# Cross-attention query projection moved to plain fp32, with the max and q work rescheduled over the steps

A Trainium2 kernel in raw Bass, reviewed for correctness before it was run.

## The reference

~~~python
import numpy as np
import jax
import jax.numpy as jnp
def _softmax(x, axis=-1):
    return jax.nn.softmax(x, axis=axis)
def _gelu(x):
    return jax.nn.gelu(x, approximate=True)
def _silu(x):
    return jax.nn.silu(x)
def _sigmoid(x):
    return jax.nn.sigmoid(x)
def _layernorm(x, axis=-1, eps=1e-05):
    m = jnp.mean(x, axis=axis, keepdims=True)
    v = jnp.var(x, axis=axis, keepdims=True)
    return (x - m) / jnp.sqrt(v + eps)
def _scatter_add(tgt, idx, src, axis=0):
    return tgt.at[idx].add(src)
def _segment_sum(src, seg, n):
    return jax.ops.segment_sum(src, seg, n)
kernel_name = 'mk_decoder_preln_d1_seqx_r8_279111'
def setup_inputs(seed: int=0):
    np.random.seed(seed)
    _w = jnp.asarray
    def _rec_inputs():
        import jax
        import jax.numpy as jnp
        _rk = jax.random.key(seed)
        x = 7.22e-05 + 1 * jax.random.normal(jax.random.fold_in(_rk, 1), (16, 100, 128), jnp.float32)
        _lenS = 100 - jax.random.randint(jax.random.fold_in(_rk, 7), (16,), 0, max(1, 100 // 4) + 1, jnp.int32)
        _lenS2 = 1444 - jax.random.randint(jax.random.fold_in(_rk, 8), (16,), 0, max(1, 1444 // 4) + 1, jnp.int32)
        _ctx_768P = jax.random.normal(jax.random.fold_in(_rk, 11), (16, 16, 96), jnp.float32)
        _ctx_768c = jax.random.dirichlet(jax.random.fold_in(_rk, 511), 0.3 * jnp.ones((16,), jnp.float32), (16, 1444))
        _ctx_768t = jnp.einsum('bsk,bkd->bsd', _ctx_768c, _ctx_768P)
        _ctx_768t = _ctx_768t * jax.lax.rsqrt(jnp.mean(jnp.square(_ctx_768t)) + 1e-12) * 0.953939
        ctx_768 = 2.09791e-05 + 1.00001 * (_ctx_768t + 0.3 * jax.random.normal(jax.random.fold_in(_rk, 611), (16, 1444, 96), jnp.float32))
        return (x, ctx_768)
    x, ctx_768 = _rec_inputs()
    def _L0_attn_setup():
        import jax, jax.numpy as jnp
        import numpy as np
        B, M, D = (4, 256, 128)
        def _rope_tables(m, d):
            i = jnp.arange(d // 2, dtype=jnp.float32)
            phi = jnp.power(10000.0, -2.0 * (i - 1.0) / d)
            pos = jnp.arange(m, dtype=jnp.float32)
            ang = pos[:, None] * phi[None, :]
            return (jnp.cos(ang), jnp.sin(ang))
        def _apply_rope(t, cos, sin):
            te = t[..., 0::2]
            to = t[..., 1::2]
            oe = te * cos + to * sin
            oo = -te * sin + to * cos
            return jnp.stack([oe, oo], axis=-1).reshape(t.shape)
        key = jax.random.key(seed)
        k1, k2, k3, k4 = jax.random.split(key, 4)
        x = jax.random.normal(k1, (B, M, D), dtype=jnp.float32)
        scale = 0.02
        wq = jax.random.normal(k2, (D, D), dtype=jnp.float32) * scale
        wk = jax.random.normal(k3, (D, D), dtype=jnp.float32) * scale
        wv = jax.random.normal(k4, (D, D), dtype=jnp.float32) * scale
        return {'x': x, 'wq': wq, 'wk': wk, 'wv': wv}
    _L0_attn_all = _L0_attn_setup()
    _L0_attn_in = {k: v for k, v in _L0_attn_all.items() if k in ('wq', 'wk', 'wv')}
    del _L0_attn_all
    def _L0_xattn_setup():
        import jax, jax.numpy as jnp
        import numpy as np
        HEADS = 16
        DIM_HEAD = 64
        key = jax.random.key(seed)
        ks = jax.random.split(key, 7)
        B, Nq, Dq = (4, 256, 128)
        Nk, Dc = (128, 96)
        inner = HEADS * DIM_HEAD
        sq = 1.0 / np.sqrt(Dq)
        sc = 1.0 / np.sqrt(Dc)
        si = 1.0 / np.sqrt(inner)
        return {'x': jax.random.normal(ks[0], (B, Nq, Dq), dtype=jnp.float32), 'context': jax.random.normal(ks[1], (B, Nk, Dc), dtype=jnp.float32), 'Wq': jax.random.normal(ks[2], (Dq, inner), dtype=jnp.float32) * sq, 'Wk': jax.random.normal(ks[3], (Dc, inner), dtype=jnp.float32) * sc, 'Wv': jax.random.normal(ks[4], (Dc, inner), dtype=jnp.float32) * sc, 'Wo': jax.random.normal(ks[5], (inner, Dq), dtype=jnp.float32) * si, 'bo': jax.random.normal(ks[6], (Dq,), dtype=jnp.float32) * 0.01}
    _L0_xattn_all = _L0_xattn_setup()
    _L0_xattn_in = {k: v for k, v in _L0_xattn_all.items() if k in ('Wq', 'Wk', 'Wv', 'Wo', 'bo')}
    del _L0_xattn_all
    def _L0_ffn_setup():
        import jax, jax.numpy as jnp
        import numpy as np
        B, S, D_IN, D_OUT = (16, 512, 128, 128)
        ACT_BITS = 8
        QB = float(2 ** (ACT_BITS - 1) - 1)
        key = jax.random.key(seed)
        k1, k2, k3 = jax.random.split(key, 3)
        x = jax.random.normal(k1, (B, S, D_IN), dtype=jnp.float32)
        ternary_weight = jax.random.randint(k2, (D_OUT, D_IN), 0, 3, dtype=jnp.int32)
        bias = jax.random.normal(k3, (D_OUT,), dtype=jnp.float32)
        act_scale = (jnp.max(jnp.abs(x)) / QB).astype(jnp.float32)
        return {'x': x, 'ternary_weight': ternary_weight, 'bias': bias, 'act_scale': act_scale}
    _L0_ffn_all = _L0_ffn_setup()
    _L0_ffn_in = {k: v for k, v in _L0_ffn_all.items() if k in ('ternary_weight', 'bias', 'act_scale')}
    del _L0_ffn_all
    return {'x': x, 'ctx_768': ctx_768, 'L0_attn_wq': _L0_attn_in['wq'], 'L0_attn_wk': _L0_attn_in['wk'], 'L0_attn_wv': _L0_attn_in['wv'], 'L0_xattn_Wq': _L0_xattn_in['Wq'], 'L0_xattn_Wk': _L0_xattn_in['Wk'], 'L0_xattn_Wv': _L0_xattn_in['Wv'], 'L0_xattn_Wo': _L0_xattn_in['Wo'], 'L0_xattn_bo': _L0_xattn_in['bo'], 'L0_ffn_ternary_weight': _L0_ffn_in['ternary_weight'], 'L0_ffn_bias': _L0_ffn_in['bias'], 'L0_ffn_act_scale': _L0_ffn_in['act_scale']}
def reference(x, ctx_768, L0_attn_wq, L0_attn_wk, L0_attn_wv, L0_xattn_Wq, L0_xattn_Wk, L0_xattn_Wv, L0_xattn_Wo, L0_xattn_bo, L0_ffn_ternary_weight, L0_ffn_bias, L0_ffn_act_scale):
    import jax
    import jax.numpy as jnp
    def _L0_attn_ref(x, wq, wk, wv):
        import jax, jax.numpy as jnp
        import numpy as np
        B, M, D = (4, 256, 128)
        def _rope_tables(m, d):
            i = jnp.arange(d // 2, dtype=jnp.float32)
            phi = jnp.power(10000.0, -2.0 * (i - 1.0) / d)
            pos = jnp.arange(m, dtype=jnp.float32)
            ang = pos[:, None] * phi[None, :]
            return (jnp.cos(ang), jnp.sin(ang))
        def _apply_rope(t, cos, sin):
            te = t[..., 0::2]
            to = t[..., 1::2]
            oe = te * cos + to * sin
            oo = -te * sin + to * cos
            return jnp.stack([oe, oo], axis=-1).reshape(t.shape)
        b, m, d = x.shape
        q = x @ wq.T
        k = x @ wk.T
        v = x @ wv.T
        cos, sin = _rope_tables(m, d)
        qr = _apply_rope(q, cos, sin)
        kr = _apply_rope(k, cos, sin)
        scores = jnp.einsum('bqd,bkd->bqk', qr, kr) / jnp.sqrt(jnp.float32(d))
        causal = jnp.tril(jnp.ones((m, m), dtype=bool))
        scores = jnp.where(causal[None, :, :], scores, jnp.finfo(scores.dtype).min)
        attn = jax.nn.softmax(scores, axis=-1)
        return jnp.einsum('bqk,bkd->bqd', attn, v)
    def _L0_xattn_ref(x, context, Wq, Wk, Wv, Wo, bo):
        import jax, jax.numpy as jnp
        import numpy as np
        HEADS = 16
        DIM_HEAD = 64
        B, Nq, _ = x.shape
        Nk = context.shape[1]
        h, dh = (HEADS, DIM_HEAD)
        q = (x @ Wq).reshape(B, Nq, h, dh)
        k = (context @ Wk).reshape(B, Nk, h, dh)
        v = (context @ Wv).reshape(B, Nk, h, dh)
        scale = 1.0 / jnp.sqrt(jnp.asarray(dh, dtype=x.dtype))
        scores = jnp.einsum('bqhd,bkhd->bhqk', q, k) * scale
        attn = jax.nn.softmax(scores, axis=-1)
        out = jnp.einsum('bhqk,bkhd->bqhd', attn, v).reshape(B, Nq, h * dh)
        return out @ Wo + bo
    def _L0_ffn_ref(x, ternary_weight, bias, act_scale):
        import jax, jax.numpy as jnp
        import numpy as np
        B, S, D_IN, D_OUT = (16, 512, 128, 128)
        ACT_BITS = 8
        QB = float(2 ** (ACT_BITS - 1) - 1)
        scale = jnp.maximum(act_scale, 1e-05)
        x_int = jnp.clip(jnp.round(x / scale), -QB, QB)
        x_dq = jnp.nan_to_num(x_int * scale, nan=0.0, posinf=10000.0, neginf=-10000.0)
        w = ternary_weight.astype(jnp.float32) - 1.0
        return jnp.einsum('bsi,oi->bso', x_dq, w) + bias
    x = x + _L0_attn_ref(_layernorm(x, axis=-1), L0_attn_wq, L0_attn_wk, L0_attn_wv)
    x = x + _L0_xattn_ref(_layernorm(x, axis=-1), ctx_768, L0_xattn_Wq, L0_xattn_Wk, L0_xattn_Wv, L0_xattn_Wo, L0_xattn_bo)
    x = x + _L0_ffn_ref(_layernorm(x, axis=-1), L0_ffn_ternary_weight, L0_ffn_bias, L0_ffn_act_scale)
    return x
_drawn_inputs = setup_inputs
def setup_inputs(seed=0):
    import zlib
    import numpy as np
    out = dict(_drawn_inputs(seed))
    spreads = {}
    factors = {'L0_attn_wq': 8.0, 'L0_attn_wk': 8.0, 'L0_xattn_bo': 4.075}
    for name, (base, spread) in spreads.items():
        noise = np.random.default_rng([zlib.crc32(name.encode()), seed]).standard_normal(out[name].shape)
        drawn = base * np.exp(spread * noise) if base else spread * noise
        out[name] = jnp.asarray(drawn.astype(out[name].dtype))
    for name, factor in factors.items():
        out[name] = (out[name] * factor).astype(out[name].dtype)
    return out
~~~

## The kernel before

This version passed the check below.

Parts that the change does not touch are left out, as marked.

~~~python
from contextlib import ExitStack
import concourse.bass as bass
from concourse import mybir
def decoder_layer(nc, x_in, ctx_in, ctxT_in, wself_in, wqT_in, wkT_in, wvT_in, wo_in, bo_in,
                  tern_in, fbias_in, ascale_in, cos_in, sin_in, out):
    F32, F32R, I32 = mybir.dt.float32, mybir.dt.float32r, mybir.dt.int32
    ALU, ACT, AX = mybir.AluOpType, mybir.ActivationFunctionType, mybir.AxisListType
    B, S, D = x_in.shape
    NK, DC = ctx_in.shape[1:]
    DH, H, _ = wqT_in.shape
    T = B * S
    P = nc.NUM_PARTITIONS
    Q = H * S
    NCH = -(-NK // P)
    FULL = NK // P
    REST = NK - FULL * P
    BLK = 4 * S
    PAIR = 2 * BLK
    NP = Q // PAIR
    STEPS = NP * NCH
    LAG = 2
    RING = 3
    QT = -(-Q // P)
    PIECES = 3
    PW = 482
    PAT = [0, PW, NK - PW]
    QB = H // 4
    PARTS = 4
    EPS = 1e-5
    MAGIC = 1.5 * 2.0 ** 23
    QMAX = 127.0
    FLT_MAX = 3.4028234663852886e38
    LOOPED = 12
    assert STEPS % RING == 0 and STEPS % 2 == 0 and Q % PAIR == 0 and BLK <= 512
    with ExitStack() as stack:
        def sb(name, shape, dt=F32):
            return stack.enter_context(nc.sbuf_tensor(name, shape, dt))
        def two(name, shape, dt=F32):
            return [sb(f"{name}{i}", shape, dt) for i in range(2)]
        def sem(name):
            return stack.enter_context(nc.semaphore(name))
        X = sb("X", [S, B, D])
        M_hi = sb("M_hi", [D, H, DC], F32R)
        M_lo = sb("M_lo", [D, H, DC], F32R)
        G = sb("G", [DC, H, D])
        wqT = sb("wqT", [DH, H, D])
        wkT = sb("wkT", [DH, H, DC])
        wvT = sb("wvT", [DH, H, DC])
        wo = sb("wo", [DH, H, D])
        ident = sb("ident", [P, P])
        wself = sb("wself", [D, 5, D])
        cosT = sb("cosT", [D, S])
        sinT = sb("sinT", [D, S])
        mask = sb("mask", [S, S])
        bo_bc = sb("bo_bc", [S, D])
        fb_bc = sb("fb_bc", [S, D])
# ... lines 57 to 60 left out
        minus_half = sb("minus_half", [S, 1])
        q_hi = two("q_hi", [DC + 1, Q], F32R)
        q_lo = two("q_lo", [DC, Q], F32R)
        cT_hi = two("cT_hi", [DC + 1, NCH * P], F32R)
        cT_lo = two("cT_lo", [DC, NCH * P], F32R)
# ... lines 66 to 83 left out
        rs1, rs2, rs3 = (sb(f"rs{i}", [S, 1]) for i in (1, 2, 3))
        xn1 = two("xn1", [S, D])
        xnT = two("xnT", [D, S])
        rt = sb("rt", [D, 2, S])
        rt2 = sb("rt2", [D, 2, S])
        qk = two("qk", [D, 2, S])
        V = two("V", [S, D])
        sc = two("sc", [S, S])
        nsmax = two("nsmax", [S, 1])
        ssum = two("ssum", [S, 1])
        rsum = two("rsum", [S, 1])
        prT = two("prT", [S, S])
        x1 = two("x1", [S, D])
        xn2 = two("xn2", [S, D])
        x2T_hi = two("x2T_hi", [D, S], F32R)
        x2T_lo = two("x2T_lo", [D, S], F32R)
        x2 = sb("x2", [S, D])
        x2b = sb("x2b", [S, D])
        xq = sb("xq", [S, D])
        xneg = sb("xneg", [S, D])
        xdT = sb("xdT", [D, S])
        result = two("result", [S, D])
        banks = stack.enter_context(nc.psum_tensor("banks", [P, 8, 512], F32))
        ST, OUT, MISC = 0, 4, 6
        block = stack.enter_context(nc.Block())
        x_in_s, x_rest_s = sem("x_in_s"), sem("x_rest_s")
        w_in_s, small_in_s = sem("w_in_s"), sem("small_in_s")
        ctx_in_s = sem("ctx_in_s")
        row_in_s = sem("row_in_s")
        sums_in_s = sem("sums_in_s")
        rrow_in_s = sem("rrow_in_s")
        out_s = sem("out_s")
        const_s = sem("const_s")
        mg_ready = sem("mg_ready")
        st_ready = sem("st_ready")
        pv_done = sem("pv_done")
        misc_ready = sem("misc_ready")
        max0_ready = sem("max0_ready")
        mhi_done, g_done = sem("mhi_done"), sem("g_done")
        exp_done, hi_done = sem("exp_done"), sem("hi_done")
        o_evac = sem("o_evac")
        qhi_done = sem("qhi_done")
        cThi_done, cNhi_done = sem("cThi_done"), sem("cNhi_done")
        sexp_done = sem("sexp_done")
        x2hi_done = sem("x2hi_done")
        vchain = sem("vchain")
        mlo_done = sem("mlo_done")
        lo_done = sem("lo_done")
        misc_free = sem("misc_free")
        max0_done = sem("max0_done")
        negmax_done, recip_done = sem("negmax_done"), sem("recip_done")
        rope_done, smax_done = sem("rope_done"), sem("smax_done")
        stats_done = [sem(f"stats{i}_done") for i in (1, 2, 3)]
        xn1_done, xn2_done, xd_done = sem("xn1_done"), sem("xn2_done"), sem("xd_done")
        wffn_done = sem("wffn_done")
        pchain = sem("pchain")
        cTlo_done, cNlo_done, on_done = sem("cTlo_done"), sem("cNlo_done"), sem("on_done")
        rstd_done = [sem(f"rstd{i}_done") for i in (1, 2, 3)]
        x1b_done, x2b_done = sem("x1b_done"), sem("x2b_done")
        def at_least(eng, s, value):
            if not isinstance(value, int) or value > 0:
                eng.wait_ge(s, value)
        SELF = ("T1", "QK", "V", "S", "PT", "AO", "T2")
        START = [("T1", 0), ("T1", 1), ("QK", 0), ("V", 0), ("QK", 1), ("V", 1), ("S", 0), ("S", 1),
                 ("PT", 0), ("PT", 1), ("AO", 0), ("AO", 1), ("T2", 0), ("T2", 1)]
        NSTART = len(START) + QB + 1
        MAX_END = 21
        AT = {s: [] for s in range(STEPS)}
        for what, s in zip(SELF[:-1], (3, 4, 5, 6, 9, 10)):
            AT[s].append((what, 0, 2))
        for s in range(2, MAX_END):
            for k in range(-(-(s - 2) * QT * PIECES // (MAX_END - 2)), -(-(s - 1) * QT * PIECES // (MAX_END - 2))):
                AT[s].append(("max", k, 1))
        AT[MAX_END].append(("negmax", 0, 1))
        for what, s in (("T3", 19), ("F", 21)):
            AT[s].append((what, 0, -1))
        LATE = ("q", "y", "T2")
        for j in range(QB):
            AT[2 * j].append(("q", j, 1))
        AT[12].append(("y", 0, -1))
        AT[15].append(("T2", 0, 2))
        def present(b, away):
            return not isinstance(b, int) or 0 <= b + away < B
        def length(b):
            return sum(present(b, away) for items in AT.values() for _, _, away in items)
        FULLBODY = sum(len(items) for items in AT.values())
        assert FULLBODY % 2 == 0
        def base(b):
            if isinstance(b, int):
                return NSTART + sum(length(i) for i in range(b))
            return NSTART + length(0) - FULLBODY + b * FULLBODY
        def body_uses(b):
            k, found = 0, []
            parity = base(b if isinstance(b, int) else 1)
            for items in AT.values():
                found.append([])
                for what, j, away in items:
                    if present(b, away):
                        found[-1].append((what, j, away, base(b) + k, MISC + (parity + k) % 2))
                        k += 1
# ... lines 184 to 223 left out
        GBANKS = [4, 5, 0, 1]
        @block.sync
        def _(sp):
# ... lines 227 to 242 left out
            def split_done(n):
# ... lines 244 to 246 left out
                sp.wait_ge(cNlo_done, n + 1)
            def move_negmax(n, par, use):
                sp.wait_ge(misc_free, use + 1)
                full = Q // P
                sp.dma_start(q_hi[par][DC:DC + 1, 0:full * P].bitcast(F32),
                             negmaxT[0:full, :].bitcast(F32)).then_inc(row_in_s, 16)
                sp.dma_start(q_hi[par][DC:DC + 1, full * P:Q].bitcast(F32),
                             negmaxT[full:QT, P - (Q - full * P):P].bitcast(F32)).then_inc(row_in_s, 16)
            def move_sums(n):
                sp.wait_ge(o_evac, NP * (n + 1))
                sp.dma_start(sums[:, :], o_sb[DC:DC + 1, :].rearrange("p (h s) -> p h s", h=H)).then_inc(sums_in_s, 16)
                sp.wait_ge(recip_done, n + 1)
                sp.dma_start(rrow[:, :].rearrange("p (h s) -> p h s", h=H), rsums[:, :]).then_inc(rrow_in_s, 16)
            def store(n, par, use):
                sp.wait_ge(misc_free, use + 1)
                sp.dma_start(out[n, :, :], result[par][:, :]).then_inc(out_s, 16)
            split_done(0)
# ... lines 264 to 281 left out
        NCONST = 4 + 2 * 7
        @block.gpsimd
        def _(pool):
# ... lines 285 to 318 left out
            def split_T(n, par, rows_in=0):
# ... lines 320 to 325 left out
                nc.gpsimd.tensor_tensor(out=cT_lo[par][:, half:NK], in0=cT_raw[:, half:NK],
                                        in1=cT_hi[par][0:DC, half:NK].bitcast(F32), op=ALU.subtract).then_inc(cTlo_done, 1)
            def split_N(n, par):
                pool.wait_ge(cNhi_done, n + 1)
# ... lines 330 to 332 left out
                nc.gpsimd.tensor_tensor(out=cN_lo[par][0:REST, FULL, :], in0=cN_raw[0:REST, FULL, :],
                                        in1=cN_hi[par][0:REST, FULL, 0:DC].bitcast(F32), op=ALU.subtract).then_inc(cNlo_done, 1)
            def normalize(n):
                if isinstance(n, int):
# ... lines 337 to 353 left out
            def body(b, par):
# ... lines 355 to 357 left out
                if present(b, 1):
                    split_T(b + 1, 1 - par, b if present(b, -1) else 0)
                if present(b, -1):
                    normalize(b - 1)
                if present(b, 1):
                    split_N(b + 1, 1 - par)
                if present(b, 2):
                    power(1, b + 2, ve2, mv2, rs2)
                    residual(b + 2, par)
                if present(b, -1):
                    ffn_input(b - 1)
            batches(pool, body)
            order.enter(B)
            normalize(B - 1)
            ffn_input(B - 1)
        @block.scalar
        def _(act):
            def self_exp(n, par):
                act.wait_ge(smax_done, n + 1)
                nc.scalar.activation(sc[par][:, :], sc[par][:, :], ACT.Exp, bias=nsmax[par][:, :],
                                     accum_out=ssum[par][:, :]).then_inc(sexp_done, 1)
            def high_x2(n, par, use, bank):
                act.wait_ge(misc_ready, use + 1)
                nc.scalar.activation(x2T_hi[par][:, :], banks[:, bank, 0:S], ACT.Copy).then_inc(x2hi_done, 1)
            def high_N(n, par, part):
                if part == 0:
                    act.wait_ge(ctx_in_s, (n + 1) * 48)
                    at_least(act, pv_done, (n - 1) * STEPS)
                if part < PARTS - 1:
                    chunks = slice(part * FULL // (PARTS - 1), (part + 1) * FULL // (PARTS - 1))
                    nc.scalar.activation(cN_hi[par][:, chunks, 0:DC], cN_raw[:, chunks, :], ACT.Copy)
                else:
                    nc.scalar.activation(cN_hi[par][0:REST, FULL, 0:DC], cN_raw[0:REST, FULL, :],
                                         ACT.Copy).then_inc(cNhi_done, 1)
            def high_q(n, par, j, use, bank):
                act.wait_ge(misc_ready, use + 1)
                nc.scalar.activation(q_hi[par][0:DC, j * BLK:(j + 1) * BLK], banks[0:DC, bank, 0:BLK],
                                     ACT.Copy).then_inc(qhi_done, 1)
            def evacuate(n, pair, y_use=None):
                act.wait_ge(pv_done, n * STEPS + (pair + 1) * NCH)
                if y_use is not None:
                    act.wait_ge(misc_ready, y_use + 1)
                nc.scalar.activation(o_sb[:, pair * PAIR:(pair + 1) * PAIR].rearrange("p (a q) -> p a q", a=2),
                                     banks[0:DC + 1, OUT:OUT + 2, 0:BLK], ACT.Copy).then_inc(o_evac, 1)
            def g_bank(j):
                act.wait_ge(mg_ready, 5 + j)
                nc.scalar.activation(G[:, 4 * j:4 * j + 4, :],
                                     banks[0:DC, GBANKS[j], :].rearrange("p (h d) -> p h d", h=4),
                                     ACT.Copy).then_inc(g_done, 1)
            for j in range(4):
                act.wait_ge(mg_ready, j + 1)
                nc.scalar.activation(M_hi[:, 4 * j:4 * j + 4, :],
                                     banks[:, j, 0:4 * DC].rearrange("p (h d) -> p h d", h=4),
                                     ACT.Copy).then_inc(mhi_done, 1)
            act.wait_ge(const_s, NCONST // 2 + 2)
            for part in range(PARTS):
                high_N(0, 0, part)
            for j in range(2):
                g_bank(j)
            for n in range(2):
                self_exp(n, n)
            for j in range(2, 4):
                g_bank(j)
            for n in range(2):
                high_x2(n, n, START.index(("T2", n)), MISC + START.index(("T2", n)) % 2)
            for j in range(QB):
                high_q(0, 0, j, len(START) + j, MISC + (len(START) + j) % 2)
            act.wait_ge(const_s, NCONST)
            def body(b, par):
                at = body_uses(b)
                for s in range(STEPS):
                    n = b * STEPS + s
                    pair = banks[:, ST + 2 * (s % 2):ST + 2 * (s % 2) + 2, 0:BLK]
                    act.wait_ge(st_ready, n + 1)
                    at_least(act, lo_done, n - 1)
                    nc.scalar.activation(pr[:, s % 2, :].rearrange("p (a q) -> p a q", a=2), pair, ACT.Exp,
                                         scale=float(DH) ** -0.5).then_inc(exp_done, 1)
                    at_least(act, pv_done, n - RING + 1)
                    nc.scalar.activation(pr_hi[:, s % RING, :].rearrange("p (a q) -> p a q", a=2), pair, ACT.Exp,
                                         scale=float(DH) ** -0.5).then_inc(hi_done, 1)
                    if s == LAG - 1 and present(b, -1):
                        evacuate(b - 1, NP - 1)
                    if s == NCH + LAG - 1:
                        evacuate(b, 0, use_of(b, "y") if present(b, -1) else None)
                    for what, j, away, use, bank in at[s]:
                        if what == "q":
                            high_q(b + 1, 1 - par, j, use, bank)
                        elif what == "T2":
                            high_x2(b + 2, par, use, bank)
                    if present(b, 1) and 4 <= s < 4 + PARTS:
                        high_N(b + 1, 1 - par, s - 4)
                    if s == 7 and present(b, 2):
                        self_exp(b + 2, par)
            batches(act, body)
            evacuate(B - 1, NP - 1)
        @block.vector
        def _(dve):
            order = Order(dve, vchain, 10)
            order.base = 0
            link = order.link
            def stats(st, x):
# ... lines 459 to 461 left out
            def normalized(i, n, dst, x, mv, rs, done):
                dve.wait_ge(rstd_done[i], n + 1)
                return nc.vector.tensor_scalar(dst, x, mv[:, 0:1], rs[:, :], ALU.subtract, ALU.mult).then_inc(done, 1)
            def row(n):
                return X[:, bass.ds(n, 1), :].rearrange("p a d -> p (a d)")
            def consume(n, par, what, j, use, bank):
                dve.wait_ge(misc_ready, use + 1)
                here = banks[:, bank, :]
                if what == "q":
                    dve.wait_ge(qhi_done, n * QB + j + 1)
                    nc.vector.tensor_tensor(q_lo[par][:, j * BLK:(j + 1) * BLK], here[0:DC, 0:BLK],
                                            q_hi[par][0:DC, j * BLK:(j + 1) * BLK].bitcast(F32),
                                            ALU.subtract).then_inc(misc_free, 1)
                elif what == "max":
                    t, p = divmod(j, PIECES)
                    nc.vector.tensor_reduce(maxes[:, t, p:p + 1], here[:, 0:PW], AX.X,
                                            ALU.max).then_inc(misc_free, 1)
                    if j == QT * PIECES - 1:
                        dve.wait_ge(misc_free, use + 1)
                        nc.vector.tensor_reduce(negmax[:, :], maxes[:, :, :], AX.X, ALU.max,
                                                negate=True).then_inc(negmax_done, 1)
                elif what == "negmax":
                    at_least(dve, row_in_s, n * 32)
                    nc.vector.tensor_copy(negmaxT[:, :], here[0:QT, 0:P]).then_inc(misc_free, 1)
                elif what == "T1":
                    nc.vector.tensor_copy(xnT[par][:, :], here[:, 0:S]).then_inc(misc_free, 1)
                elif what == "QK":
                    v = here[:, 0:4 * S].rearrange("p (a m s) -> p a m s", a=2, m=2)
# ... lines 490 to 492 left out
                    nc.vector.tensor_tensor(rt2[:, :, :], v[:, :, 1, :],
                                            sinT[:, :].unsqueeze(1).to_broadcast([D, 2, S]),
                                            ALU.mult).then_inc(misc_free, 1)
                    dve.wait_ge(misc_free, use + 1)
                    order.wait()
                    nc.vector.tensor_tensor(qk[par][:, :, :], rt[:, :, :], rt2[:, :, :], ALU.add).then_inc(rope_done, 1)
                elif what == "V":
                    nc.vector.tensor_copy(V[par][:, :], here[0:S, 0:D]).then_inc(misc_free, 1)
                elif what == "S":
                    nc.vector.scalar_tensor_tensor(out=sc[par][:, :], in0=here[0:S, 0:S], scalar=float(D) ** -0.5,
                                                   in1=mask[:, :], op0=ALU.mult, op1=ALU.add).then_inc(misc_free, 1)
                    dve.wait_ge(misc_free, use + 1)
                    nc.vector.tensor_reduce(nsmax[par][:, :], sc[par][:, :], AX.X, ALU.max,
                                            negate=True).then_inc(smax_done, 1)
                elif what == "PT":
                    nc.vector.tensor_copy(prT[par][:, :], here[0:S, 0:S]).then_inc(misc_free, 1)
                    dve.wait_ge(sexp_done, n + 1)
                    order.mark(nc.vector.reciprocal(rsum[par][:, :], ssum[par][:, :]))
                elif what == "AO":
                    order.wait()
                    nc.vector.scalar_tensor_tensor(out=x1[par][:, :], in0=here[0:S, 0:D], scalar=rsum[par][:, :],
                                                   in1=row(n), op0=ALU.mult, op1=ALU.add).then_inc(misc_free, 1)
                    dve.wait_ge(misc_free, use + 1)
                    stats(st2, x1[par][:, :])
                elif what == "T2":
                    dve.wait_ge(x2hi_done, n + 1)
                    nc.vector.tensor_tensor(x2T_lo[par][:, :], here[:, 0:S], x2T_hi[par][:, :].bitcast(F32),
                                            ALU.subtract).then_inc(misc_free, 1)
                elif what == "y":
                    dve.wait_ge(x1b_done, n + 1)
                    nc.vector.tensor_tensor(x2[:, :], here[0:S, 0:D], row(n), ALU.add).then_inc(misc_free, 1)
                    dve.wait_ge(misc_free, use + 1)
                    stats(st3, x2[:, :])
                elif what == "T3":
                    nc.vector.tensor_copy(xdT[:, :], here[:, 0:S]).then_inc(misc_free, 1)
                elif what == "F":
                    dve.wait_ge(x2b_done, n + 1)
                    at_least(dve, out_s, n * 16)
                    nc.vector.tensor_tensor(result[par][:, :], here[0:S, 0:D], x2b[:, :], ALU.add).then_inc(misc_free, 1)
            def quantize(part):
                if part == 0:
                    order.wait()
                    link(nc.vector.tensor_scalar(xneg[:, :], xq[:, :], scl[:, 3:4], 0.0, ALU.mult, ALU.min))
                    link(nc.vector.tensor_scalar(xq[:, :], xq[:, :], scl[:, 3:4], 0.0, ALU.mult, ALU.max))
                elif part == 1:
                    link(nc.vector.scalar_tensor_tensor(out=xq[:, :], in0=xq[:, :], scalar=QMAX, in1=xneg[:, :],
                                                        op0=ALU.min, op1=ALU.add))
                    link(nc.vector.tensor_scalar(xq[:, :], xq[:, :], -QMAX, MAGIC, ALU.max, ALU.add))
                else:
                    nc.vector.tensor_scalar(xq[:, :], xq[:, :], MAGIC, scl[:, 2:3], ALU.subtract,
                                            ALU.mult).then_inc(xd_done, 1)
            def high_T(n, par, half):
                if half == 0:
                    dve.wait_ge(ctx_in_s, (n + 1) * 48)
# ... lines 547 to 549 left out
            def normalize3(n):
                dve.wait_ge(rstd_done[2], n + 1)
                order.mark(nc.vector.tensor_scalar(xq[:, :], x2[:, :], mv3[:, 0:1], rs3[:, :], ALU.subtract, ALU.mult))
            def start(what, n):
                k = START.index((what, n))
                consume(n, n, what, 0, k, MISC + k % 2)
            dve.wait_ge(x_in_s, 16)
            for n in (0, 1):
                if n:
                    dve.wait_ge(rstd_done[0], 1)
                    dve.wait_ge(xn1_done, 1)
                stats(st1, X[:, n, :])
                order.wait()
                aggregate(0, st1, mv1)
                normalized(0, n, xn1[n][:, :], X[:, n, :], mv1, rs1, xn1_done)
            for what, n in START[:2]:
                start(what, n)
            for j in range(4):
                dve.wait_ge(mhi_done, j + 1)
                nc.vector.tensor_tensor(M_lo[:, 4 * j:4 * j + 4, :],
                                        banks[:, j, 0:4 * DC].rearrange("p (h d) -> p h d", h=4),
                                        M_hi[:, 4 * j:4 * j + 4, :].bitcast(F32), ALU.subtract).then_inc(mlo_done, 1)
            dve.wait_ge(const_s, NCONST // 2 + 2)
            high_T(0, 0, 0)
            high_T(0, 0, 1)
            dve.wait_ge(small_in_s, 16 * 7)
            for what, n in START[2:10]:
                start(what, n)
            order.wait()
            for n in (0, 1):
                if n:
                    dve.wait_ge(rstd_done[1], 1)
                    dve.wait_ge(xn2_done, 1)
                start("AO", n)
                order.wait()
                aggregate(1, st2, mv2)
                normalized(1, n, xn2[n][:, :], x1[n][:, :], mv2, rs2, xn2_done)
            start("T2", 0)
            start("T2", 1)
            nc.vector.tensor_scalar(wffn[:, :], tern[:, :], 1.0, None, ALU.subtract).then_inc(wffn_done, 1)
            link(nc.vector.tensor_scalar(scl[:, 1:2], scl[:, 0:1], 0.0, None, ALU.mult))
            link(nc.vector.tensor_scalar(scl[:, 3:4], scl[:, 0:1], 1e-5, scl[:, 1:2], ALU.max, ALU.add))
            link(nc.vector.reciprocal(scl[:, 3:4], scl[:, 3:4]))
            link(nc.vector.tensor_scalar(scl[:, 2:3], scl[:, 0:1], 1e-5, FLT_MAX, ALU.max, ALU.min))
            for j in range(QB):
                k = len(START) + j
                consume(0, 0, "q", j, k, MISC + k % 2)
            for t in range(QT):
                dve.wait_ge(max0_ready, t + 1)
                nc.vector.tensor_reduce(maxes[:, t, 0:1], banks[:, PIECES * (t % 2):PIECES * (t % 2) + PIECES, 0:PW],
                                        AX.XY, ALU.max).then_inc(max0_done, 1)
            dve.wait_ge(max0_done, QT)
            nc.vector.tensor_scalar(negmax[:, :], maxes[:, :, 0], -1.0, None, ALU.mult).then_inc(negmax_done, 1)
            consume(0, 0, "negmax", 0, NSTART - 1, MISC + (NSTART - 1) % 2)
            dve.wait_ge(x_rest_s, 16)
            def body(b, par):
                at = body_uses(b)
                order.enter(b)
                for s in range(STEPS):
                    n = b * STEPS + s
                    whats = [what for what, *_ in at[s]]
                    if s < 2 and present(b, 1):
                        high_T(b + 1, 1 - par, s)
                    if present(b, 2):
                        if s == 0:
                            stats(st1, row(b + 2))
                        if s == 2:
                            normalized(0, b + 2, xn1[par][:, :], row(b + 2), mv1, rs1, xn1_done)
                        if s == 12:
                            normalized(1, b + 2, xn2[par][:, :], x1[par][:, :], mv2, rs2, xn2_done)
                    if present(b, -1):
                        if s == 15:
                            normalize3(b - 1)
                        if 16 <= s <= 18:
                            quantize(s - 16)
                    for what, j, away, use, bank in at[s]:
                        if what not in LATE:
                            consume(b + away, par if away == 2 else 1 - par, what, j, use, bank)
                    y_before = s > 0 and "y" in [what for what, *_ in at[s - 1]]
                    if s == 0 or "AO" in whats or y_before:
                        order.wait()
# ... lines 631 to 633 left out
                    nc.vector.tensor_tensor(pr_lo[:, s % RING, :], pr[:, s % 2, :],
                                            pr_hi[:, s % RING, :].bitcast(F32), ALU.subtract).then_inc(lo_done, 1)
                    if s == 0 and present(b, 2):
                        aggregate(0, st1, mv1)
# ... lines 638 to 650 left out
            nc.vector.reciprocal(rsums[:, :], sums[:, :]).then_inc(recip_done, 1)
            consume(B - 1, 1, "y", 0, base(B), MISC + base(B) % 2)
            order.wait()
            aggregate(2, st3, mv3)
            normalize3(B - 1)
            for part in range(3):
                quantize(part)
            consume(B - 1, 1, "T3", 0, base(B) + 1, MISC + (base(B) + 1) % 2)
            consume(B - 1, 1, "F", 0, base(B) + 2, MISC + (base(B) + 2) % 2)
        @block.tensor
        def _(pe):
            def fill(n, par, what, j, use, bank):
                at_least(pe, misc_free, use - 1)
                here = banks[:, bank, :]
                if what == "q":
                    for i in range(4):
                        h = 4 * j + i
                        o = here[0:DC, i * S:(i + 1) * S]
                        nc.tensor.matmul(o, M_hi[:, h, :], x2T_hi[par][:, :], start=True, stop=False)
                        nc.tensor.matmul(o, M_hi[:, h, :], x2T_lo[par][:, :], start=False, stop=False)
                        mm = nc.tensor.matmul(o, M_lo[:, h, :], x2T_hi[par][:, :], start=False, stop=True)
                elif what == "max":
                    t, p = divmod(j, PIECES)
                    if j == 0:
                        pe.wait_ge(cThi_done, 2 * (n + 1))
                    bank_of = [(qtile(i) + P - 1) // BLK for i in range(QT)]
                    if p == 0 and (t == 0 or bank_of[t] > bank_of[t - 1]):
                        pe.wait_ge(qhi_done, n * QB + bank_of[t] + 1)
                    mm = nc.tensor.matmul(here[:, 0:PW], q_hi[par][0:DC, qtile(t):qtile(t) + P],
                                          cT_hi[par][0:DC, PAT[p]:PAT[p] + PW], start=True, stop=True)
                elif what == "negmax":
                    pe.wait_ge(negmax_done, n + 1)
                    mm = nc.tensor.transpose(here[0:QT, 0:P], negmax[:, :], ident[:, :])
                elif what == "T1":
                    pe.wait_ge(xn1_done, n + 1)
                    mm = nc.tensor.transpose(here[:, 0:S], xn1[par][:, :], ident[0:S, 0:S])
                elif what == "QK":
                    pe.wait_ge(misc_free, use)
                    for m in range(4):
                        mm = nc.tensor.matmul(here[:, m * S:(m + 1) * S], wself[:, m, :], xnT[par][:, :],
                                              start=True, stop=True)
                elif what == "V":
# ... lines 693 to 699 left out
                elif what == "AO":
                    pe.wait_ge(misc_free, use)
                    mm = nc.tensor.matmul(here[0:S, 0:D], prT[par][:, :], V[par][:, :], start=True, stop=True)
                elif what == "T2":
                    pe.wait_ge(xn2_done, n + 1)
                    mm = nc.tensor.transpose(here[:, 0:S], xn2[par][:, :], ident[0:S, 0:S])
                elif what == "y":
                    pe.wait_ge(on_done, n + 1)
                    for h in range(H):
                        mm = nc.tensor.matmul(here[0:S, 0:D], o_sb[0:DC, h * S:(h + 1) * S], G[:, h, :],
                                              start=(h == 0), stop=(h == H - 1))
                elif what == "T3":
                    pe.wait_ge(xd_done, n + 1)
                    mm = nc.tensor.transpose(here[:, 0:S], xq[:, :], ident[0:S, 0:S])
                elif what == "F":
                    pe.wait_ge(misc_free, use)
                    mm = nc.tensor.matmul(here[0:S, 0:D], xdT[:, :], wffn[:, :], start=True, stop=True)
                mm.then_inc(misc_ready, 1)
            def start(what, n):
                k = START.index((what, n))
                fill(n, n, what, 0, k, MISC + k % 2)
            def m_banks():
                for j in range(4):
                    for i in range(4):
                        mm = nc.tensor.matmul(banks[:, j, i * DC:(i + 1) * DC], wqT[:, 4 * j + i, :],
                                              wkT[:, 4 * j + i, :], start=True, stop=True)
                    mm.then_inc(mg_ready, 1)
            def g_bank(j):
                if GBANKS[j] < 4:
                    pe.wait_ge(mlo_done, GBANKS[j] + 1)
                for i in range(4):
                    mm = nc.tensor.matmul(banks[0:DC, GBANKS[j], i * D:(i + 1) * D], wvT[:, 4 * j + i, :],
                                          wo[:, 4 * j + i, :], start=True, stop=True)
                mm.then_inc(mg_ready, 1)
            pe.wait_ge(const_s, 4)
            start("T1", 0)
            start("T1", 1)
            pe.wait_ge(w_in_s, 64)
            m_banks()
            pe.wait_ge(small_in_s, 16 * 7)
            for what, n in START[2:6]:
                start(what, n)
            g_bank(0)
            g_bank(1)
            start("S", 0)
            start("S", 1)
            g_bank(2)
            g_bank(3)
            for what, n in START[8:]:
                start(what, n)
            pe.wait_ge(mlo_done, 4)
            pe.wait_ge(g_done, 4)
            for j in range(QB):
                k = len(START) + j
                fill(0, 0, "q", j, k, MISC + k % 2)
            pe.wait_ge(cThi_done, 2)
            pe.wait_ge(qhi_done, QB)
            for t in range(QT):
                at_least(pe, max0_done, t - 1)
                for p in range(PIECES):
                    mm = nc.tensor.matmul(banks[:, PIECES * (t % 2) + p, 0:PW], q_hi[0][0:DC, qtile(t):qtile(t) + P],
                                          cT_hi[0][0:DC, PAT[p]:PAT[p] + PW], start=True, stop=True)
                mm.then_inc(max0_ready, 1)
            fill(0, 0, "negmax", 0, NSTART - 1, MISC + (NSTART - 1) % 2)
            pe.wait_ge(max0_done, QT)
            pe.wait_ge(wffn_done, 1)
            pe.wait_ge(const_s, NCONST)
            def scores(b, par, s, i):
# ... lines 768 to 782 left out
                if i == 2:
                    mm.then_inc(st_ready, 1)
            def values(b, par, s, i):
                pair, c = divmod(s, NCH)
# ... lines 787 to 802 left out
                if i == 2:
                    mm.then_inc(pv_done, 1)
            def body(b, par):
                at = body_uses(b)
# ... lines 807 to 822 left out
def kernel(x, ctx_768, L0_attn_wq, L0_attn_wk, L0_attn_wv, L0_xattn_Wq, L0_xattn_Wk, L0_xattn_Wv,
# ... lines 824 to 827 left out
    B, S, D = x.shape
    NK, DC = ctx_768.shape[1:]
    DH = 64
    H = L0_xattn_Wq.shape[1] // DH
    P = 128
# ... lines 833 to 856 left out
    for name, a in named.items():
        a = np.ascontiguousarray(a)
        arrays["in_" + name] = a
        args.append(nc.dram_tensor("in_" + name, a.shape, mybir.dt.from_np(a.dtype), kind="ExternalInput").ap())
    args.append(nc.dram_tensor("out", (B, S, D), mybir.dt.float32, kind="ExternalOutput").ap())
# ... lines 862 to 865 left out
~~~

## The change

The query projection used to be built from split M and x2T halves in three matmuls per head. It now uses one fp32 M and one fp32 x2T with a single matmul per head, which removes the extra evacuations, subtractions and semaphores. The running-max pieces are laid out by an explicit per-step table that starts one step earlier. The q blocks are spread over steps 0, 2, 5 and 8, and both halves of the context copy are made at step 0.

~~~diff
--- before.py
+++ after.py
@@ -39,10 +39,9 @@
             return [sb(f"{name}{i}", shape, dt) for i in range(2)]
         def sem(name):
             return stack.enter_context(nc.semaphore(name))
         X = sb("X", [S, B, D])
-        M_hi = sb("M_hi", [D, H, DC], F32R)
-        M_lo = sb("M_lo", [D, H, DC], F32R)
+        M = sb("M", [D, H, DC])
         G = sb("G", [DC, H, D])
         wqT = sb("wqT", [DH, H, D])
         wkT = sb("wkT", [DH, H, DC])
         wvT = sb("wvT", [DH, H, DC])
@@ -94,10 +93,9 @@
         rsum = two("rsum", [S, 1])
         prT = two("prT", [S, S])
         x1 = two("x1", [S, D])
         xn2 = two("xn2", [S, D])
-        x2T_hi = two("x2T_hi", [D, S], F32R)
-        x2T_lo = two("x2T_lo", [D, S], F32R)
+        x2T = two("x2T", [D, S])
         x2 = sb("x2", [S, D])
         x2b = sb("x2b", [S, D])
         xq = sb("xq", [S, D])
         xneg = sb("xneg", [S, D])
@@ -118,17 +116,15 @@
         st_ready = sem("st_ready")
         pv_done = sem("pv_done")
         misc_ready = sem("misc_ready")
         max0_ready = sem("max0_ready")
-        mhi_done, g_done = sem("mhi_done"), sem("g_done")
+        m_done, g_done = sem("m_done"), sem("g_done")
         exp_done, hi_done = sem("exp_done"), sem("hi_done")
         o_evac = sem("o_evac")
         qhi_done = sem("qhi_done")
         cThi_done, cNhi_done = sem("cThi_done"), sem("cNhi_done")
         sexp_done = sem("sexp_done")
-        x2hi_done = sem("x2hi_done")
         vchain = sem("vchain")
-        mlo_done = sem("mlo_done")
         lo_done = sem("lo_done")
         misc_free = sem("misc_free")
         max0_done = sem("max0_done")
         negmax_done, recip_done = sem("negmax_done"), sem("recip_done")
@@ -146,21 +142,25 @@
         SELF = ("T1", "QK", "V", "S", "PT", "AO", "T2")
         START = [("T1", 0), ("T1", 1), ("QK", 0), ("V", 0), ("QK", 1), ("V", 1), ("S", 0), ("S", 1),
                  ("PT", 0), ("PT", 1), ("AO", 0), ("AO", 1), ("T2", 0), ("T2", 1)]
         NSTART = len(START) + QB + 1
-        MAX_END = 21
+        MAXES = [0, 1, 2, 1, 1, 2, 1, 3, 3, 2, 2, 3, 1, 2, 3, 2, 2, 2, 2, 2, 2]
+        MAX_END = len(MAXES)
         AT = {s: [] for s in range(STEPS)}
         for what, s in zip(SELF[:-1], (3, 4, 5, 6, 9, 10)):
             AT[s].append((what, 0, 2))
-        for s in range(2, MAX_END):
-            for k in range(-(-(s - 2) * QT * PIECES // (MAX_END - 2)), -(-(s - 1) * QT * PIECES // (MAX_END - 2))):
+        k = 0
+        for s in range(1, MAX_END):
+            for _ in range(MAXES[s]):
                 AT[s].append(("max", k, 1))
+                k += 1
+        assert k == QT * PIECES
         AT[MAX_END].append(("negmax", 0, 1))
         for what, s in (("T3", 19), ("F", 21)):
             AT[s].append((what, 0, -1))
-        LATE = ("q", "y", "T2")
+        LATE = ("q", "y")
         for j in range(QB):
-            AT[2 * j].append(("q", j, 1))
+            AT[(0, 2, 5, 8)[j]].append(("q", j, 1))
         AT[12].append(("y", 0, -1))
         AT[15].append(("T2", 0, 2))
         def present(b, away):
             return not isinstance(b, int) or 0 <= b + away < B
@@ -375,11 +375,8 @@
             def self_exp(n, par):
                 act.wait_ge(smax_done, n + 1)
                 nc.scalar.activation(sc[par][:, :], sc[par][:, :], ACT.Exp, bias=nsmax[par][:, :],
                                      accum_out=ssum[par][:, :]).then_inc(sexp_done, 1)
-            def high_x2(n, par, use, bank):
-                act.wait_ge(misc_ready, use + 1)
-                nc.scalar.activation(x2T_hi[par][:, :], banks[:, bank, 0:S], ACT.Copy).then_inc(x2hi_done, 1)
             def high_N(n, par, part):
                 if part == 0:
                     act.wait_ge(ctx_in_s, (n + 1) * 48)
                     at_least(act, pv_done, (n - 1) * STEPS)
@@ -405,11 +402,11 @@
                                      banks[0:DC, GBANKS[j], :].rearrange("p (h d) -> p h d", h=4),
                                      ACT.Copy).then_inc(g_done, 1)
             for j in range(4):
                 act.wait_ge(mg_ready, j + 1)
-                nc.scalar.activation(M_hi[:, 4 * j:4 * j + 4, :],
+                nc.scalar.activation(M[:, 4 * j:4 * j + 4, :],
                                      banks[:, j, 0:4 * DC].rearrange("p (h d) -> p h d", h=4),
-                                     ACT.Copy).then_inc(mhi_done, 1)
+                                     ACT.Copy).then_inc(m_done, 1)
             act.wait_ge(const_s, NCONST // 2 + 2)
             for part in range(PARTS):
                 high_N(0, 0, part)
             for j in range(2):
@@ -417,10 +414,8 @@
             for n in range(2):
                 self_exp(n, n)
             for j in range(2, 4):
                 g_bank(j)
-            for n in range(2):
-                high_x2(n, n, START.index(("T2", n)), MISC + START.index(("T2", n)) % 2)
             for j in range(QB):
                 high_q(0, 0, j, len(START) + j, MISC + (len(START) + j) % 2)
             act.wait_ge(const_s, NCONST)
             def body(b, par):
@@ -441,10 +436,8 @@
                         evacuate(b, 0, use_of(b, "y") if present(b, -1) else None)
                     for what, j, away, use, bank in at[s]:
                         if what == "q":
                             high_q(b + 1, 1 - par, j, use, bank)
-                        elif what == "T2":
-                            high_x2(b + 2, par, use, bank)
                     if present(b, 1) and 4 <= s < 4 + PARTS:
                         high_N(b + 1, 1 - par, s - 4)
                     if s == 7 and present(b, 2):
                         self_exp(b + 2, par)
@@ -514,11 +507,9 @@
                                                    in1=row(n), op0=ALU.mult, op1=ALU.add).then_inc(misc_free, 1)
                     dve.wait_ge(misc_free, use + 1)
                     stats(st2, x1[par][:, :])
                 elif what == "T2":
-                    dve.wait_ge(x2hi_done, n + 1)
-                    nc.vector.tensor_tensor(x2T_lo[par][:, :], here[:, 0:S], x2T_hi[par][:, :].bitcast(F32),
-                                            ALU.subtract).then_inc(misc_free, 1)
+                    nc.vector.tensor_copy(x2T[par][:, :], here[:, 0:S]).then_inc(misc_free, 1)
                 elif what == "y":
                     dve.wait_ge(x1b_done, n + 1)
                     nc.vector.tensor_tensor(x2[:, :], here[0:S, 0:D], row(n), ALU.add).then_inc(misc_free, 1)
                     dve.wait_ge(misc_free, use + 1)
@@ -563,13 +554,8 @@
                 aggregate(0, st1, mv1)
                 normalized(0, n, xn1[n][:, :], X[:, n, :], mv1, rs1, xn1_done)
             for what, n in START[:2]:
                 start(what, n)
-            for j in range(4):
-                dve.wait_ge(mhi_done, j + 1)
-                nc.vector.tensor_tensor(M_lo[:, 4 * j:4 * j + 4, :],
-                                        banks[:, j, 0:4 * DC].rearrange("p (h d) -> p h d", h=4),
-                                        M_hi[:, 4 * j:4 * j + 4, :].bitcast(F32), ALU.subtract).then_inc(mlo_done, 1)
             dve.wait_ge(const_s, NCONST // 2 + 2)
             high_T(0, 0, 0)
             high_T(0, 0, 1)
             dve.wait_ge(small_in_s, 16 * 7)
@@ -607,10 +593,11 @@
                 order.enter(b)
                 for s in range(STEPS):
                     n = b * STEPS + s
                     whats = [what for what, *_ in at[s]]
-                    if s < 2 and present(b, 1):
-                        high_T(b + 1, 1 - par, s)
+                    if s == 0 and present(b, 1):
+                        high_T(b + 1, 1 - par, 0)
+                        high_T(b + 1, 1 - par, 1)
                     if present(b, 2):
                         if s == 0:
                             stats(st1, row(b + 2))
                         if s == 2:
@@ -664,12 +651,10 @@
                 here = banks[:, bank, :]
                 if what == "q":
                     for i in range(4):
                         h = 4 * j + i
-                        o = here[0:DC, i * S:(i + 1) * S]
-                        nc.tensor.matmul(o, M_hi[:, h, :], x2T_hi[par][:, :], start=True, stop=False)
-                        nc.tensor.matmul(o, M_hi[:, h, :], x2T_lo[par][:, :], start=False, stop=False)
-                        mm = nc.tensor.matmul(o, M_lo[:, h, :], x2T_hi[par][:, :], start=False, stop=True)
+                        mm = nc.tensor.matmul(here[0:DC, i * S:(i + 1) * S], M[:, h, :], x2T[par][:, :],
+                                              start=True, stop=True)
                 elif what == "max":
                     t, p = divmod(j, PIECES)
                     if j == 0:
                         pe.wait_ge(cThi_done, 2 * (n + 1))
@@ -725,9 +710,9 @@
                                               wkT[:, 4 * j + i, :], start=True, stop=True)
                     mm.then_inc(mg_ready, 1)
             def g_bank(j):
                 if GBANKS[j] < 4:
-                    pe.wait_ge(mlo_done, GBANKS[j] + 1)
+                    pe.wait_ge(m_done, GBANKS[j] + 1)
                 for i in range(4):
                     mm = nc.tensor.matmul(banks[0:DC, GBANKS[j], i * D:(i + 1) * D], wvT[:, 4 * j + i, :],
                                           wo[:, 4 * j + i, :], start=True, stop=True)
                 mm.then_inc(mg_ready, 1)
@@ -746,9 +731,9 @@
             g_bank(2)
             g_bank(3)
             for what, n in START[8:]:
                 start(what, n)
-            pe.wait_ge(mlo_done, 4)
+            pe.wait_ge(m_done, 4)
             pe.wait_ge(g_done, 4)
             for j in range(QB):
                 k = len(START) + j
                 fill(0, 0, "q", j, k, MISC + k % 2)
~~~

## The check

The check is the build for the chip, then a run in the instruction-level simulator with its race detector on. The run must end, and the outputs must be finite and agree with the reference within bounds. The ways it can end:

A. it passes
B. a data race: two accesses to the same memory (SBUF, PSUM or DRAM) that nothing orders, a PSUM bank conflict among them
C. a semaphore race: a wait that different increments can meet, or an increment or clear that is not ordered with a wait and can change what the wait sees
D. deadlock or hang: instructions wait on each other for ever, whether the build finds the cycle, the simulator stops, or the run times out
E. NaN or inf turns up in an output or on the way
F. wrong values: finite, but they differ from the reference by more than the check allows
G. a read of memory that was never written or still holds another tile's data, or an access out of bounds
H. the build refuses the kernel: no space, an operand or instruction that the hardware rules do not allow, or a check of the builder such as low-precision accumulation
I. the chip stops the program with an error

## The review, before the run

Sizes: S=100, H=16, Q=1600, BLK=400, NCH=12, STEPS=24, QT=13, PIECES=3.

**Use numbering on the MISC banks.** This deserves the least trust, because `misc_ready` and `misc_free` are pure counts.
- `MAXES` has 21 entries and sums to 39, which equals 13·3, so `assert k == QT * PIECES` holds.
- FULLBODY is 6+39+1+2+4+1+1 = 54. It is even and unchanged, so `base()` and the bank parity still agree for register trips.
- DVE consumes non-LATE items first, so LATE items must end each list. They do: q ends steps 0, 2, 5 and 8, and y ends step 12.
- T2 left LATE and follows the two max pieces of step 15, so DVE order is still use order.

**Max against q.** `bank_of` needs block 1 from t=3 (k=9), block 2 from t=6 (k=18) and block 3 from t=9 (k=27). The table places these at steps 7, 11 and 15. The blocks are made at steps 2, 5 and 8.

Piece k=0 is now at step 1. It waits for `cThi_done` at 2(n+1) and for block 0 in `qhi_done`. Both `high_T` halves run at DVE step 0, and `high_q` 0 runs at ACT step 0 after that step's exponentials. Neither depends on a step-1 PE fill, so no cycle appears.

**Waits on the previous use.** QK, AO and F use `pe.wait_ge(misc_free, use)`, which also covers the max pieces placed between. T1, PT and T3 are consumed earlier in the same order, so their copies are complete.

The largest step list is four items. The old schedule also reached four, at steps 2, 4 and 6.

**x2T.** DVE writes it in `tensor_copy(x2T[par]...)` and PE reads it in the q fill.
- First read: use 14 waits for `misc_free` ≥ 13. T2 of batch 0 is use 12, whose increment makes 13.
- Body 0 reads x2T[1] from use 19, waiting for 18; T2 of batch 1 gives 14.
- Overwrite: T2 for b+2 comes after the q matmuls of b in PE order, and the copy waits for `misc_ready`. This is safe.

**M and banks 0–3.** ACT copies M after `mg_ready` and increments `m_done`. `g_bank` waits for `m_done` ≥ GBANKS[j]+1 before reusing banks 0 and 1. DVE no longer reads the M products in these banks, so ACT is the only reader of them to wait for. Before the first q and the first max tiles, PE waits for `m_done` 4 and `g_done` 4, which covers banks 0–5.

**cT_hi, second half at step 0.** The old contents belong to batch b−1. DVE enters body b after the `pr_lo` of that batch's last step. That subtraction reads ACT's exponentials, which waited for `st_ready`, so the last scores have finished reading. Part of `high_T` and the exact waits before `pr_lo` are among the omitted lines, but the half-0 write relied on the same order before. SP reloads the raw context only after `split_done`.

**q_hi, q_lo.** High writes wait for `misc_ready` of the q use, which follows all scores of b−1 in PE order. DVE waits for `qhi_done` before reading the same bank, so ACT and DVE do not collide there.

**maxes, negmax.** The final reduce waits for `misc_free`, and the negmax transpose and its copy come before the next body's first max write at step 1. This is safe.

**ACT without `high_x2`.** Its other writes keep their own waits, among them `lo_done`, `pv_done`, `smax_done`, and y's `misc_ready` at step 13. None leaned on the removed T2 wait.

**vchain.** No link or mark was added or removed, so the count of 10 per body is unchanged.

**Operands and numerics.** M and x2T are both F32. The matmul is [128,96] against [128,100] into 96 partitions, four outputs in 400 columns of one bank. Each output is a single start/stop group, so the PSUM page's warning that a starting matmul clears the bank's written bits does no harm. QK already uses this pattern in fp32. Dropping the split loses no precision. All 96×400 values that ACT and DVE read are written.

**Omitted lines.** A leftover use of a removed name there would stop the build. The visible uses are all replaced.

Chances: A 0.91, B 0.025, C 0.01, D 0.025, E 0.003, F 0.01, G 0.004, H 0.01, I 0.003.

Forecast: A

## The result

The version passed the check.

## Why

The version passed. The result says that the simulated run showed no race, deadlock or wrong value; which line carries which part is read from the code.

**Use numbers on the MISC banks.** `misc_ready` and `misc_free` are plain counts, so PE and DVE must take uses in one order. `MAXES` adds up to 39, which is `QT * PIECES` = 13·3. A body has 6+39+1+2+4+1+1 = 54 uses, so both asserts hold and bank parity survives the loop. DVE takes items outside `LATE = ("q", "y")` first, so a late item must be last in its list. It is: q ends steps 0, 2, 5 and 8, and y ends step 12. A max piece placed after a q in one list would have let DVE free a later use first, and PE would then have trusted a count that covered the wrong bank.

**Max pieces against q blocks.** In the max fill, PE stands at `pe.wait_ge(qhi_done, n * QB + bank_of[t] + 1)`. ACT raises that count only after PE's own q fill. So each q fill must come before the pieces that need it.
- `bank_of` first rises to 1, 2 and 3 at t = 3, 6 and 9, which is k = 9, 18 and 27.
- The running sum of `MAXES` puts those pieces at steps 7, 11 and 15. The q fills are at 2, 5 and 8.
- Piece 0 is at step 1, after q block 0 at step 0.

A table that put k = 9 before step 2 would have left PE waiting for a count that its own later fill feeds. That would be a deadlock.

**x2T.** DVE writes it in `nc.vector.tensor_copy(x2T[par][:, :], here[:, 0:S]).then_inc(misc_free, 1)`. PE reads it behind `at_least(pe, misc_free, use - 1)`.
- The first q fill is use 14 and waits for 13. The T2 of batch 0 is use 12, and its increment makes 13.
- In body 0 the first q fill is use 19 and waits for 18. The T2 of batch 1 makes 14.
- Before the buffer is written again, DVE has already waited on `misc_ready` for the q fills that read it.

With the T2 copy left on ACT and no semaphore of its own, the count would not have covered it.

**M and banks 0 and 1.** ACT is now the only reader of the M products there, through `ACT.Copy).then_inc(m_done, 1)`. PE waits in `pe.wait_ge(m_done, GBANKS[j] + 1)` before it reuses banks 0 and 1. `pe.wait_ge(m_done, 4)` stands before the first read of `M` and before the first max tiles. Had DVE still read those banks for a low half, `m_done` by itself would not have covered that read.

**Both halves of cT_hi at step 0.** The scores of batch b−1 are the last readers of `cT_hi[1 - par]`. The exponentials wait for those scores with `act.wait_ge(st_ready, n + 1)`, and the last `pr_lo` of that batch uses the exponentials. The half-0 copy already stood at step 0 in the version that passed before.

**Numerics.** The q fill is now one closed matmul per head on fp32 operands, the form the QK fill already used.

**Not settled.** Part of `high_T`, the wait before `pr_lo`, the operands of `scores`, the definition of `qtile` and the placing of the PE fills lie in lines left out. No run removes a single wait, so none is shown to be necessary. The error margin is not shown. The slips above were not run.

## On a chip

The pass says that the race detector found no unordered accesses in the simulated run; no chip run is shown. The PSUM page of the Trainium skill says two engines on one bank and quadrant at once raise an error and can corrupt data, so the ACT and DVE turns on the q banks rest on the `qhi_done` wait there too. How the fp32 projection rounds on the chip next to the old split is not shown by anything here.

## The review in hindsight

The review was right. The step that decided it was turning the schedule into numbers: 39 pieces, 54 uses, and k = 9, 18 and 27 at steps 7, 11 and 15 against q blocks at 2, 5 and 8. That closed the two likeliest failures, a skewed use count and PE waiting on its own later fill.

The x2T counts (13 at use 14, 18 at use 19) replaced the removed semaphore with a line-by-line argument instead of trust in the `misc_free` name.

Two places were thinner. "None leaned on the removed T2 wait" follows a list of some of the waits that remain but does not walk each ACT write. "Dropping the split loses no precision" is asserted from the dtypes; the pass does not contradict it, but no error figure is shown. The cT_hi argument rests partly on lines left out, and the review said so.

## What to carry to other kernels

When a semaphore is removed, find the remaining count that now covers the buffer and work out its value at the first read, in the first loop body and at the next overwrite. When a bank loses a reader, check that the wait before its reuse covers the readers that remain. When work moves between steps of a schedule with counted uses, recount the total, check that producer and consumer take uses in one order, and check that no wait in an engine's stream depends, directly or through another engine, on work that stands later in that same stream.
